# A change to a kernel

A Trainium2 kernel in raw Bass. Each change is traced through the code before it is run; then its result is given, and at the end why.

## The inputs

From the reference program:

~~~python
kernel_name = 'mk_gnn_resnorm_d1_gnn_r16_bf87d7'
_drawn_inputs = setup_inputs
def setup_inputs(seed: int=0):
    np.random.seed(seed)
    _w = jnp.asarray
    def _rec_inputs():
        import jax
        import jax.numpy as jnp
        _gk = jax.random.key(seed)
        x = 0.0002542 + 0.9999 * jax.random.normal(jax.random.fold_in(_gk, 1), (6250, 128), jnp.float32)
        src = jax.random.randint(jax.random.fold_in(_gk, 2), (100000,), 0, 6250, jnp.int32)
        dst = jnp.minimum((6250 * jax.random.uniform(jax.random.fold_in(_gk, 3), (100000,)) ** 2.0).astype(jnp.int32), 99999)
        _o = jnp.argsort(dst, stable=True)
        src = src[_o]
        dst = dst[_o]
        edge_type_4 = jax.random.randint(jax.random.fold_in(_gk, 12), (100000,), 0, 4, jnp.int32)
        return (x, src, dst, edge_type_4)
    x, src, dst, edge_type_4 = _rec_inputs()
    def _L0_gnn_setup():
        import jax, jax.numpy as jnp
        import numpy as np
        N_NODES = 6250
        N_EDGES = 40000
        D = 128
        N_REL = 4
        N_LAYERS = 3
        def _rgcn_conv(x, edge_index, edge_type, W, root, bias):
            src, dst = (edge_index[0], edge_index[1])
            x_src = x[src]
            out = x @ root + bias
            for r in range(N_REL):
                mask = (edge_type == r).astype(x.dtype)
                s = jax.ops.segment_sum(x_src * mask[:, None], dst, num_segments=N_NODES)
                c = jax.ops.segment_sum(mask, dst, num_segments=N_NODES)
                mean = s / jnp.maximum(c, 1.0)[:, None]
                out = out + mean @ W[r]
            return out
        key = jax.random.key(seed)
        k = jax.random.split(key, 6)
        edge_index = jax.random.randint(k[0], (2, N_EDGES), 0, N_NODES, dtype=jnp.int32)
        edge_type = jax.random.randint(k[1], (N_EDGES,), 0, N_REL, dtype=jnp.int32)
        x_init = jax.random.normal(k[2], (N_NODES, D), dtype=jnp.float32)
        scale = 1.0 / np.sqrt(D)
        weights = jax.random.normal(k[3], (N_LAYERS, N_REL, D, D), dtype=jnp.float32) * scale
        roots = jax.random.normal(k[4], (N_LAYERS, D, D), dtype=jnp.float32) * scale
        biases = jax.random.normal(k[5], (N_LAYERS, D), dtype=jnp.float32) * 0.01
        return {'edge_index': edge_index, 'edge_type': edge_type, 'x_init': x_init, 'weights': weights, 'roots': roots, 'biases': biases}
    _L0_gnn_all = _L0_gnn_setup()
    _L0_gnn_in = {k: v for k, v in _L0_gnn_all.items() if k in ('weights', 'roots', 'biases')}
    del _L0_gnn_all
    return {'x': x, 'src': src, 'dst': dst, 'edge_type_4': edge_type_4, 'L0_gnn_weights': _L0_gnn_in['weights'], 'L0_gnn_roots': _L0_gnn_in['roots'], 'L0_gnn_biases': _L0_gnn_in['biases']}
def setup_inputs(seed=0):
    import zlib
    import numpy as np
    out = dict(_drawn_inputs(seed))
    spreads = {}
    factors = {'L0_gnn_biases': 7.639}
    for name, (base, spread) in spreads.items():
        noise = np.random.default_rng([zlib.crc32(name.encode()), seed]).standard_normal(out[name].shape)
        drawn = base * np.exp(spread * noise) if base else spread * noise
        out[name] = jnp.asarray(drawn.astype(out[name].dtype))
    for name, factor in factors.items():
        out[name] = (out[name] * factor).astype(out[name].dtype)
    return out
~~~

## The kernel

This version passes the check below. Parts that the changes do not touch are left out, as marked.

~~~python
import math
import numpy as np
import concourse.bass as bass
import concourse.mybir as mybir
from contextlib import ExitStack
F32 = mybir.dt.float32
I32 = mybir.dt.int32
U8 = mybir.dt.uint8
BF16 = mybir.dt.bfloat16
F16 = mybir.dt.float16
ALU = mybir.AluOpType
ACT = mybir.ActivationFunctionType
AX = mybir.AxisListType
P = 128
D = 128
NR = 4
# ... lines 17 to 23 left out
CH = 7
class Plan:
    def __init__(self, N, E):
        self.N, self.E = N, E
# ... lines 28 to 30 left out
        self.NB = NB = -(-N // P)
        node = lambda g: N * (g / NG) ** 2
        self.need = [max(0, int((node(g) - 96) // P)) for g in range(2 * NP)]
        self.win = []
# ... lines 35 to 45 left out
        self.TH = 4 * g
        self.slot0, n = [], 0
        for _, _, c in self.win:
# ... lines 49 to 51 left out
        last = self.win[-1][0]
# ... lines 53 to 57 left out
        self.chunks = [list(range(a, min(a + CH, NB))) for a in range(0, NB, CH)]
        self.phases, cur = [], []
        for w, (a, b, _) in enumerate(self.win):
# ... lines 61 to 67 left out
    pl = Plan(N, E)
    e = np.arange(P, dtype=np.float32)
    base, cap = [], []
    for w, (_, _, c) in enumerate(pl.win):
# ... lines 72 to 85 left out
def schedule(pl, R):
    gather, land = 1.04, 2.5
    sparse = list(range(pl.G1, pl.NG))
    NS, W, NCH = len(sparse), len(pl.win), len(pl.chunks)
    ntile = [min(4, pl.NT - 4 * g) for g in sparse]
    pieces = [(w, g) for w, (a, b, _) in enumerate(pl.win) for g in range(a, b)]
    layers, pools = [], []
    for li in range(NL):
# ... lines 94 to 104 left out
        dense, NX = [], -(-pl.NB // 4)
        if li:
            dense += [("X", b) for b in range(NX)]
        for w in range(W):
            for k in range(NCH):
                if w == 0 and li == 0:
# ... lines 111 to 116 stand in the diff
        late0 = set(late)
        loaded = 0
        def step_pool():
            nonlocal pool
            n = len(arrive)
            can = n < NS and (n < R or n - R < len(eaten))
            at = max(pool, eaten[n - R] if can and n >= R else 0.0)
            hungry = left and len(recorded) - (left[0][1] > pl.win[left[0][0]][0]) < started + 1
# ... lines 125 to 138 left out
        while True:
# ... lines 140 to 146 left out
            nx = dense[0] if dense else None
            if nx and nx[0] == "C" and li == 0 and loaded <= nx[1]:
                nx = None
# ... lines 150 to 171 left out
            elif nx:
                dense.pop(0)
                items.append(nx)
                if nx[0] == "X":
                    pe += 1.2
# ... lines 177 to 185 stand in the diff
                ahead = []
                if n < len(arrive):
                    ahead.append(arrive[n])
                if li == 0 and loaded in recorded:
                    ahead.append(recorded[loaded])
                if ahead and min(ahead) > pe:
                    pe = min(ahead)
# ... lines 193 to 198 left out
        for w in range(W - 1):
            at, to = items.index(("G", w)), items.index(("C", w + 1, 0))
# ... lines 201 to 205 left out
def rgcn_kernel(nc, x, src, dst, typ, weights, roots, biases, c_ident, c_iota, c_tri, c_col, c_valid, c_need,
                c_most, c_iota16, c_bucket, out):
    N, E = x.shape[0], src.shape[0]
    pl = Plan(N, E)
    NP, NG, NT, NB, NSL, TH = pl.NP, pl.NG, pl.NT, pl.NB, pl.NSL, pl.TH
# ... lines 211 to 213 left out
    R = 12
    NS = 3
    YS = 4
    NO = 6
    AS = 3
# ... lines 219 to 221 left out
    W = len(pl.win)
    NCH = len(pl.chunks)
    NX = -(-NB // 4)
# ... lines 225 to 229 left out
    layers, pools = schedule(pl, R)
# ... lines 231 to 237 left out
    for li, items in enumerate(layers):
        for n, it in enumerate(items):
# ... lines 240 to 260 left out
        last = max([n for n, g in enumerate(sparse) if pl.need[g] <= k])
        return acc_of[li, ("S", last)]
    y_no = {(0, k): k for k in range(NB)}
    for li, items in enumerate(layers):
        for it in items:
# ... lines 266 to 268 left out
    for li, items in enumerate(layers):
        for it in items:
            if it[0] in "SG":
                g_of[li, it] = len(g_uses)
                g_uses.append(("s_acc", acc_of[li, it]))
            elif it[0] == "E":
                g_of[li, it] = len(g_uses)
                g_uses.append(("s_rev", y_no[li + 1, it[1]] + 1))
    chunk_no = {}
    for li, items in enumerate(layers):
        for it in items:
            if it[0] == "C":
# ... lines 281 to 293 stand in the diff
        ps = lambda name, shape: ctx.enter_context(nc.psum_tensor(name, shape, F32))
        sem = lambda name: ctx.enter_context(nc.semaphore(name))
        ctx.enter_context(nc.allow_non_contiguous_dma("the biases, one element a partition"))
        Y = [nc.dram_tensor(f"ytab{i}", [NK, D], F32).ap() for i in range(2)]
        acc_dram = nc.dram_tensor("acc_dram", [(NB + 1) * P, D], F32).ap()
        NC = -(-(NK + P) // P)
        cnt_dram = nc.dram_tensor("cnt_dram", [NC * P, 1], F32).ap()
        cf_dram = nc.dram_tensor("cf_dram", [NP, 2 * NR], F32).ap()
        over = max(b - a for a, b, _ in pl.win) * 512
        rec_dram = nc.dram_tensor("rec_dram", [NSL * P + over, 2], F32).ap()
        a_dram = [nc.dram_tensor(f"a_dram{w}", [P, NB * NR * P], F16).ap() for w in range(W)]
        ident, iota, tri = sb("ident", [P, P]), sb("iota", [P, P]), sb("tri", [P, 2, P])
# ... lines 306 to 312 stand in the diff
        carry = sb("carry", [NR, 2, NP + 2])
        cin = sb("cin", [NP, 2, NR])
        chk = sb("chk", [NP, 8])
        viol = sb("viol", [P, 4])
        basew = sb("basew", [P, W + 1])
        starts = [g for g, _, _ in pl.win] + [pl.G1]
        NF = starts[-1] // 2 + 1
        cfirst = sb("cfirst", [NP, 2, NR])
        cfb = sb("cfb", [P, NF, 2, NR])
        delta = sb("delta", [P, W])
# ... lines 323 to 325 left out
        relc, wc, dstc = sb("relc", [P, NT4]), sb("wc", [P, NT4]), sb("dstc", [P, NT4])
        posc = sb("posc", [P, TH], I32)
        recv = sb("recv", [P, TH, 2])
        B = [sb("node0", [P, NW]), sb("node1", [P, NW])]
        wt = sb("wt", [P, NL, NR, D])
        rt = sb("rt", [P, NL, D])
        bt = sb("bt", [P, NL])
# ... lines 333 to 338 stand in the diff
        tot = V[:, 2 * W * NB:3 * W * NB].rearrange("p (w b) -> p w b", b=NB)
        offs = V[:, 3 * W * NB:4 * W * NB].rearrange("p (w b) -> p w b", b=NB)
        assert 3 * TH + 4 * (NP + 2) <= NS * 4 * P
        sv = S[:].rearrange("p s i c -> p (s i c)")
        blk, tmpi, relw = (sv[:, i * TH:(i + 1) * TH] for i in range(3))
        blk, tmpi = blk.bitcast(I32), tmpi.bitcast(I32)
        rowt = sv[0:NR, 3 * TH:3 * TH + 4 * (NP + 2)].rearrange("r (a b c) -> r a b c", a=2, b=2)
        ms, left = V[:, 0:NR * P], V[:, NR * P:3 * NR * P]
        oh = V[:, NR * P:NR * P + NO * (1 + NR) * P // 2].bitcast(BF16).rearrange("p (v c) -> p v c", v=NO)
        ohs, ohk = oh[:, :, 0:P], oh[:, :, P:(1 + NR) * P]
# ... lines 349 to 351 left out
        rs = sb("rs", [P, 4])
        epst = sb("epst", [P, 1])
        xn = ring[:, 0:NB * P].rearrange("p (k f) -> p k f", f=D)
# ... lines 355 to 361 stand in the diff
        valid, a_idx, a_dstf, a_rel, a_w = (row(i) for i in range(5, 10))
        same_p, same_n, mask, fwd, bwd = row(2), row(3), row(4), row(6), row(7)
        sc = U[:, 10 * RW:10 * RW + scn + 1]
        m8 = U[:, 10 * RW + scn + 1:10 * RW + scn + 1 + -(-scn // 4)].bitcast(U8)
        xs = U[:, 0:xw].bitcast(BF16).rearrange("p (s k f) -> p s k f", s=3, f=D)
        aring = U[:, xw:xw + aw].bitcast(F16).rearrange("p (s i c) -> p s i c", s=AS, c=NR * P)
        cinv = U[:, xw + aw:xw + aw + cw].rearrange("p (w c) -> p w c", c=NR * P)
# ... lines 369 to 371 left out
        psY = [ps("psY0", [P, 512]), ps("psY1", [P, 512])]
        psT = [ps("psT0", [P, 512]), ps("psT1", [P, 512])]
        psD, psB = ps("psD", [P, 512]), ps("psB", [P, 512])
# ... lines 375 to 388 stand in the diff
        dview = dst.rearrange("(a e) -> a e", a=1)
        nxt0 = min(7, NB - 2)
        def node_src(li):
# ... lines 392 to 415 left out
        def a_view(w, k):
            ks = pl.chunks[k]
# ... lines 418 to 422 left out
        def sync_engine(e):
            e.dma_start(ident[:], c_ident).then_inc(q["s_c"], 16)
# ... lines 425 to 431 left out
            e.dma_start(iota[:], c_iota).then_inc(q["s_e0"], 16)
# ... lines 433 to 436 left out
            if nf < NB:
                e.dma_start(xn[0:bw[-1], NB - 1, :], x[nf * P:N, :]).then_inc(q["s_x1"], 16)
# ... lines 439 to 443 left out
            for t, c in ((need_t, c_need), (most_t, c_most), (valid, c_valid), (tri, c_tri),
                         (dumpc, c_col), (iota16, c_iota16)):
                e.dma_start(t if t is valid else t[:], c).then_inc(q["s_e1"], 16)
# ... lines 447 to 451 left out
            e.wait_ge(q["s_rf"], 1)
            e.dma_start(rec_dram[0:NSL * P, :].rearrange("(p c) a -> p (c a)", p=P), recs[:].rearrange("p c a -> p (c a)")).then_inc(q["s_pf"], 16)
# ... lines 454 to 457 left out
        def z_plan():
            total = [0] * NZ
            for b, ks in enumerate(lasts):
                parts = 1 if (bw[ks[-1]] == P or len(ks) == 1) else 2
# ... lines 462 to 467 left out
        def z_parts(ks):
            full = [k for k in ks if bw[k] == P]
            parts = [(0, len(full), P)] if full else []
            if len(full) < len(ks):
                parts.append((len(full), len(ks), bw[ks[-1]]))
            return parts
        def node_rows(t, k0, m, rr):
            if rr == P:
                return t[P * k0:P * (k0 + m), :].rearrange("(k p) f -> p k f", p=P)
            return t[P * k0:P * k0 + rr, :].rearrange("(k p) f -> p k f", k=1)
        def sp_fast(e):
            def load_chunk(li, w, k):
                cc = chunk_no[li, ("C", w, k)]
                e.wait_ge(q["s_dn"], cc - AS + 1)
                e.wait_ge(s_as[cc % AS], 16 * (cc // AS))
                e.dma_start(aring[:, cc % AS, 0:len(pl.chunks[k]), :], a_view(w, k)).then_inc(s_as[cc % AS], 16)
            order = [(w, k) for w in range(W) for k in range(NCH)]
# ... lines 485 to 494 stand in the diff
                    if li == 1:
                        for s in range(AS):
                            e.wait_ge(s_as[s], 16 * len(range(s, W * NCH, AS)))
# ... lines 498 to 500 left out
                def z_load(b):
                    ks = lasts[b]
                    if b >= NZ:
                        e.wait_ge(s_z[b % NZ], z_uses[b - NZ][1])
                    for a, c, rr in z_parts(ks):
                        e.dma_start(zx[0:rr, b % NZ, a:c, :], node_rows(x, ks[a], c - a, rr)).then_inc(s_z[b % NZ], 16)
# ... lines 507 to 510 left out
                for it in items:
                    if it[0] == "R":
                        w = it[1]
                        c = pl.win[w][2]
                        e.wait_ge(s_sc[w], 16 * 4 * (pl.win[w][1] - pl.win[w][0]))
                        lo = pl.slot0[w]
                        e.dma_start(recs[:, lo:lo + NB * c, :].rearrange("p (i c) a -> p i (c a)", c=c),
                                    rec_dram[lo * P:(lo + NB * c) * P, :].rearrange("(i p c) a -> p i (c a)", p=P, c=c)
# ... lines 519 to 527 stand in the diff
                        if li == 0:
                            i = pl.chunks[k][-1]
                            e.wait_ge(q["s_tA"], t_uses[t_of[li, it, i]][1])
                            e.dma_start(a_view(w, k), aring[:, cc % AS, 0:len(pl.chunks[k]), :]).then_inc(s_as[cc % AS], 16)
                        else:
                            at = w * NCH + k + 2
                            if at < len(order):
                                load_chunk(li, *order[at])
                    elif it[0] == "E":
                        store_y(e, li + 1, it[1])
                    elif it[0] == "L":
# ... lines 539 to 541 left out
                        for a, c, rr in z_parts(it[1]):
                            e.dma_start(node_rows(out, it[1][a], c - a, rr), zx[0:rr, b % NZ, a:c, :]).then_inc(s_z[b % NZ], 16)
# ... lines 544 to 556 left out
        for li in range(NL):
# ... lines 558 to 563 left out
        def gather(e, li, s):
# ... lines 565 to 567 left out
            for i, t in enumerate(tiles[sparse[s]]):
                m = rows_of[t]
                at = (n % R) * 512 + i * P
# ... lines 571 to 590 left out
        def pool_part(e, li, what):
# ... lines 592 to 594 left out
            _, w, g = what
            e.wait_ge(q["s_pos"], [i for i, p in enumerate(pl.phases) if w in p][0] + 1)
# ... lines 597 to 605 left out
        def pe_block(e, li, k):
            n = y_no[li, k]
            src_b, _ = node_src(li)
# ... lines 609 to 645 left out
        def tensor_engine(e):
            def xt(k):
# ... lines 648 to 650 left out
                if k == nxt0:
                    e.wait_ge(q["s_x1"], 16 * (1 + (N % P > 0)))
                t_free(e, k)
                e.transpose(psT[k % 2][:, 0:bw[k]], xn[0:bw[k], k, :], ident[0:bw[k], 0:bw[k]]).then_inc(q["s_st"], 1)
# ... lines 655 to 690 left out
        def pe_fast(e):
# ... lines 692 to 695 left out
            for li, items in enumerate(layers):
                src_b, acc_b = node_src(li)
                for pos, it in enumerate(items):
                    if it[0] == "S":
# ... lines 700 to 704 left out
                        for i, t in enumerate(tiles[g]):
                            m = rows_of[t]
                            at = (n % R) * 512 + i * P
# ... lines 708 to 712 left out
                    elif it[0] == "X" and li:
                        u = t_of[li, it]
                        t_free(e, u)
                        ks = range(4 * it[1], min(4 * it[1] + 4, NB))
                        e.wait_ge(q["s_xt"], li * NB)
                        for j, k in enumerate(ks):
                            last = e.transpose(psT[u % 2][0:bw[k], j * D:(j + 1) * D],
                                               src_b[:, P * k:P * k + bw[k]], ident[:])
# ... lines 721 to 726 stand in the diff
                        o = g_bank(e, g_of[li, it])
                        for r in range(NR):
                            last = e.matmul(o, wt[:, li, r, :], ms[:, r * P:(r + 1) * P], start=(r == 0), stop=(r == NR - 1))
                        last.then_inc(q["s_fp"], 1)
                    elif it[0] == "L":
                        e.wait_ge(q["s_acc"], acc_at[li, pos])
                        u = t_of[li, it]
                        t_free(e, u)
                        for j, k in enumerate(it[1]):
                            last = e.transpose(psT[u % 2][0:bw[k], j * D:(j + 1) * D],
                                               acc_b[:, P * k:P * k + bw[k]], ident[:])
                        last.then_inc(q["s_fin"], 1)
        def pe_chunk(e, li, it):
            _, w, kc = it
            cc = chunk_no[li, it]
            slot = cc % AS
            ks = pl.chunks[kc]
# ... lines 744 to 753 stand in the diff
                e.wait_ge(q["s_xw"], ks[-1] // 4 + 1)
            bank = psD if li == 0 else psC[f % 2]
            def dense(i):
                m = bw[i]
# ... lines 758 to 764 stand in the diff
                    last.then_inc(q["s_dn"], 1)
            if li:
                e.wait_ge(s_as[slot], 16 * (cc // AS + 1))
            for i in ks:
                if li == 0:
# ... lines 770 to 779 stand in the diff
                    dense(i)
            if li == 0:
                dense(ks[-1])
        def act_out(e, li, k):
            n = y_no[li, k]
            _, dst_b = node_src(li)
# ... lines 786 to 804 left out
        def act_fast(e):
            first_e = [it for it in layers[0] if it[0] == "E"][0]
            e.wait_ge(q["s_v"], 8 + len(pl.phases))
            e.dma_start(cf_dram, cfirst[:].rearrange("p h r -> p (h r)")).then_inc(q["s_cf"], 16)
            e.wait_ge(q["s_cf"], 16)
            e.dma_start(cfb[:].rearrange("p g h r -> p (g h r)"),
                        cf_dram[0:NF, :].rearrange("(a g) c -> a (g c)", a=1).to_broadcast([P, NF * 2 * NR])
                        ).then_inc(q["s_cf"], 16)
            lb = 0
            for li, items in enumerate(layers):
                started = set()
                if li:
                    e.wait_ge(q["s_xw"], NX)
                for pos, it in enumerate(items):
                    if li == 0 and it == first_e:
                        e.wait_ge(q["s_xw"], NX)
                    if it[0] == "E":
# ... lines 822 to 826 left out
                        for j, k in enumerate(run):
                            e.wait_ge(q["s_acc"], added(li, pos + j))
# ... lines 829 to 833 left out
                    elif it[0] == "X":
                        def first(it):
                            if it not in started:
# ... lines 837 to 839 left out
                                last.then_inc(q["s_xa"], 1)
# ... lines 841 to 844 left out
                        e.wait_ge(q["s_xv"], n + 1)
                        for a, c, rr, o, s_in, t_in in x_parts(e, li, it, None):
                            last = e.activation(o(1), t_in, ACT.Copy)
                        last.then_inc(q["s_xc"], 1)
                    elif it[0] == "C" and li == 0:
                        _, w, kc = it
                        cc = chunk_no[li, it]
                        slot = cc % AS
                        c = pl.win[w][2]
                        if cc == 0:
                            e.wait_ge(q["s_tev"], 4)
                        if cc >= AS:
                            e.wait_ge(s_as[slot], 16 * (cc // AS))
# ... lines 858 to 864 stand in the diff
                        e.wait_ge(q["s_sq"], lb + 1)
                        e.activation(sd[:, 0:m], mv[:, 0:m, 1], ACT.Sqrt, bias=epst[:, 0:1]).then_inc(q["s_sd"], 1)
                        lb += 1
        def x_parts(e, li, it, who):
            b = it[1]
            ks = list(range(4 * b, min(4 * b + 4, NB)))
# ... lines 871 to 879 stand in the diff
            found = []
# ... lines 881 to 887 stand in the diff
                              s_in, t1[0:rr, a * P:c * P]))
            return found
        def vector_engine(e):
            done = [0]
            def link(ins):
                done[0] += 1
                ins.then_inc(q["s_v2"], 1)
                e.wait_ge(q["s_v2"], done[0])
            def ready():
                e.sem_inc(q["s_v"], 1)
            def cols(c, nth):
                e.wait_ge(q["s_tp"], nth + 1)
                cv = c[:].rearrange("p (t q) -> p q t", q=8)
                for hh in range(2):
                    last = e.tensor_copy(cv[:, 4 * hh:4 * hh + 4, :],
                                         psC[hh][:, 0:4 * NP].rearrange("p (q t) -> p q t", q=4))
                last.then_inc(q["s_tev"], 1)
            taken = [0]
            def small_there():
                taken[0] += 1
# ... lines 908 to 914 stand in the diff
            e.memset(mv[:], 1.0)
            e.memset(B[0][:, N:NW], 0.0)
            link(e.memset(B[1][:, N:NW], 0.0))
            e.wait_ge(q["s_e0"], N_E0)
            link(e.scalar_tensor_tensor(a_idx, a_src, float(NR), a_typ, ALU.mult, ALU.add))
# ... lines 920 to 924 left out
            def rank(i):
# ... lines 926 to 934 left out
                before = sc[:, 0:NB * n].rearrange("p (b t) -> p b t", t=n)
# ... lines 936 to 956 left out
                if i == 0:
                    small_there()
                    e.tensor_copy(basew[:], psGR[:, 400:400 + W + 1]).then_inc(q["s_sm"], 1)
# ... lines 960 to 966 left out
                for w in ws:
                    a, b = 4 * pl.win[w][0] - c0, 4 * pl.win[w][1] - c0
                    link(e.tensor_tensor(before[:, :, a:b], before[:, :, a:b],
                                         offs[:, w, :].unsqueeze(2).to_broadcast([P, NB, b - a]), ALU.add))
                link(e.tensor_tensor(before, before, m3, ALU.mult))
                link(e.tensor_reduce(relw[:, c0:c1], sc[:, 0:NB * n].rearrange("p (b t) -> p t b", t=n), AX.X, ALU.add))
                link(e.tensor_copy(posc[:, c0:c1], relw[:, c0:c1]))
                if i == 0:
                    records()
                e.sem_inc(q["s_pos"], 1)
# ... lines 977 to 982 stand in the diff
                link(e.tensor_tensor(delta[:], basew[:, 1:W + 1], basew[:, 0:W], ALU.subtract))
                for w, (a, b, _) in enumerate(pl.win):
                    link(e.tensor_scalar(relw[:, 4 * a:4 * b], dstc[:, 4 * a:4 * b], basew[:, w:w + 1], None, ALU.subtract))
                link(e.scalar_tensor_tensor(recv[:, :, 1], recv[:, :, 1], float(P), relw[:], ALU.mult, ALU.add))
                link(e.tensor_reduce(viol[:, 1:2], relw[:], AX.X, ALU.max))
                link(e.tensor_scalar(viol[:, 1:2], viol[:, 1:2], float(P - 1), None, ALU.is_gt))
# ... lines 989 to 1051 left out
        def dve_fast(e):
            done = [0]
            def link(ins):
                done[0] += 1
                ins.then_inc(q["s_v3"], 1)
                e.wait_ge(q["s_v3"], done[0])
# ... lines 1058 to 1066 left out
            def add(li, it, g, s_part, count):
                _, b = node_src(li)
                v = e.value_load(base_ap[0:1, base_col(g):base_col(g) + 1], min_val=0, max_val=NW - P)
                n = acc_of[li, it]
                e.wait_ge(q["s_rev"], (li + 1) * NB)
                e.wait_ge(q[s_part], count)
                if n > 1:
# ... lines 1074 to 1102 stand in the diff
            def last_stage(b, it):
                ks = it[1]
                z = zx[:, b % NZ]
                u = t_of[NL - 1, it]
                e.wait_ge(q["s_fin"], b + 1)
                e.wait_ge(s_z[b % NZ], z_uses[b][0])
                for a, c, rr in z_parts(ks):
                    last = e.tensor_tensor(z[0:rr, a:c, :], psT[u % 2][0:rr, a * D:c * D].rearrange("p (k f) -> p k f", f=D),
# ... lines 1111 to 1121 left out
            def last_stage2(b, it):
                ks = it[1]
                z = zx[:, b % NZ]
                e.wait_ge(q["s_sd"], b + 1)
                link(e.reciprocal(rs[:, 0:len(ks)], sd[:, 0:len(ks)]))
                for j, k in enumerate(ks):
                    rr = bw[k]
                    last = e.tensor_scalar(z[0:rr, j, :], z[0:rr, j, :], mv[0:rr, j, 0:1], rs[0:rr, j:j + 1],
                                           ALU.subtract, ALU.mult)
# ... lines 1131 to 1137 stand in the diff
                for pos, it in enumerate(items):
                    if pending and it[0] != "C":
                        last_stage2(*pending)
                        pending = None
                    if it[0] == "S":
                        n = li * NSG + it[1]
                        if n + 2 < NN:
                            build(n + 2)
                        if li == 0:
# ... lines 1147 to 1153 stand in the diff
                            if it not in split:
                                split.add(it)
                                m = x_no[li, it]
                                parts = x_parts(e, li, it, "DVE")
                                e.wait_ge(q["s_xa"], m + 1)
                                if m > 1:
                                    e.wait_ge(q["s_xw"], m - 1)
                                for a, c, rr, o, s_in, t_in in parts:
                                    last = e.tensor_tensor(t_in, s_in, o(0), ALU.subtract)
                                last.then_inc(q["s_xv"], 1)
# ... lines 1164 to 1166 left out
                        e.wait_ge(q["s_xv"], n + 1)
                        e.wait_ge(q["s_xc"], n + 1)
                        for a, c, rr, o, s_in, t_in in x_parts(e, li, it, None):
                            last = e.tensor_tensor(o(2), t_in, o(1), ALU.subtract)
                        last.then_inc(q["s_xw"], 1)
                    elif it[0] == "F":
                        w = it[1]
# ... lines 1174 to 1202 stand in the diff
                    elif it[0] == "L":
                        last_stage(lb, it)
                        pending = (lb, it)
                        lb += 1
            if pending:
                last_stage2(*pending)
# ... lines 1209 to 1315 left out
        def general(e, name):
            token = {n: q["t" + n] for n in ("SP", "PE", "ACT", "DVE", "POOL")}
            def emit(items, i, follows):
                for n, item in enumerate(items):
# ... lines 1320 to 1335 left out
                    if dma:
# ... lines 1337 to 1342 left out
                        if to is not None:
                            e.sem_inc(token[to[0]], 1)
                    elif to is not None:
                        ins.then_inc(token[to[0]], 1)
            if name == "DVE":
# ... lines 1348 to 1352 left out
                e.wait_ge(s_sc[0], 16 * 4 * (pl.win[0][1] - pl.win[0][0]))
# ... lines 1354 to 1356 left out
                e.sem_inc(token["DVE"], 1)
# ... lines 1358 to 1365 left out
def kernel(**inputs):
# ... lines 1367 to 1372 left out
    for name, a in given.items():
        arrays[f"in_{name}"] = a
        args.append(nc.dram_tensor(f"in_{name}", a.shape, mybir.dt.from_np(a.dtype), kind="ExternalInput").ap())
# ... lines 1376 to 1379 left out
~~~

## The check

Each version is built for the chip and then run in the instruction-level simulator with its race detector on. The run must end, and the outputs must be finite and agree with the reference within bounds. A version can fail by a data race, a semaphore race, a deadlock, NaN or inf, wrong values, a read of memory that it has not written, or a refusal by the build. The simulator fills memory that was never written with NaN and refuses most reads of bytes that still belong to an earlier tile.

## Change 1, to the kernel above

~~~diff
--- before.py
+++ after.py
@@ -111,6 +111,10 @@
                     got = sum(it[0] == "X" for it in dense)
                     dense += [("X", b) for b in range(got, pl.chunks[k][-1] // 4 + 1)]
                 dense.append(("C", w, k))
+                if li == 0 and k == max(0, NCH - 3):
+                    dense.append(("N", w))
+                if li == 0 and k == max(0, NCH - 2):
+                    dense.append(("M", w))
             dense += [("F", w), ("G", w)]
         started = 0
         done, late = pl.KH, list(range(pl.KH))
@@ -177,9 +181,11 @@
                 elif nx[0] == "C":
                     started = max(started, nx[1] + 1)
                     c = pl.win[nx[1]][2]
-                    pe += len(pl.chunks[nx[2]]) * (0.66 + (0.24 + 0.22 * c if li == 0 else 0))
-                elif nx[0] == "F":
+                    pe += len(pl.chunks[nx[2]]) * (0.66 + (0.08 + 0.22 * c if li == 0 else 0))
+                elif nx[0] in "FM":
                     pe += 0.5
+                elif nx[0] == "N":
+                    pass
                 else:
                     pe += 1.0
             elif n < NS or dense:
@@ -281,13 +287,20 @@
                 chunk_no[li, it] = len(chunk_no)
     x_no = {(li, ("X", b)): li * NX + b for li in range(NL) for b in range(NX)}
     f_no = {(li, ("F", w)): li * W + w for li in range(NL) for w in range(W)}
-    tile_no, v = {}, 0
+    pairs, first_of, of_block = [], {}, {}
     for it in layers[0]:
         if it[0] == "C":
-            for i in pl.chunks[it[2]]:
-                for c in range(pl.win[it[1]][2]):
-                    tile_no[it, i, c] = v
-                    v += 1
+            _, w, k = it
+            a, b, c = pl.win[w]
+            first_of[it] = len(pairs)
+            blocks = pl.chunks[max(0, NCH - 3)][-1] + 1
+            for i in pl.chunks[k]:
+                of_block[w, i] = len(pairs)
+                pairs += [("A", w, i, j) for j in range(c)]
+                n = 4 * (b - a)
+                if i < blocks:
+                    pairs += [("N", w, t, None) for t in range(4 * a + n * i // blocks, 4 * a + n * (i + 1) // blocks)]
+            first_of[it, "end"] = len(pairs)
     ctx = ExitStack()
     with ctx:
         sb = lambda name, shape, dt=F32: ctx.enter_context(nc.sbuf_tensor(name, shape, dt))
@@ -306,7 +319,6 @@
         lower, upper = tri[:, 0, :], tri[:, 1, :]
         dumpc = sb("dumpc", [P, 2])
         iota16 = sb("iota16", [P, NR * P], F16)
-        ones16 = sb("ones16", [P, P], F16)
         onesf = sb("onesf", [P, P])
         need_t, most_t = sb("need_t", [NP, 2]), sb("most_t", [NP, 2])
         ends = sb("ends", [NP, 2, 2, NR])
@@ -333,6 +345,8 @@
         ring = sb("ring", [P, max(R * 512, NB * P)])
         S = sb("S", [P, NS, 4, P])
         yst = sb("yst", [P, YS, NR * D])
+        tmask = sb("tmask", [P, TH, NR], BF16)
+        cn = sb("cn", [NR, P])
         recs = sb("recs", [P, NSL, 2])
         V = sb("V", [P, max(4 * W * NB, NR * P + NO * (1 + NR) * P // 2, 3 * NR * P)])
         bucket = V[:, 0:2 * W * NB].rearrange("p (a b) -> p a b", a=2)
@@ -355,7 +369,7 @@
         zx = yst[:].rearrange("p s (j f) -> p s j f", f=D)
         scn = NB * pl.SCW
         early = 10 * RW + scn + 1 + -(-scn // 4)
-        xw, aw, cw = 3 * NB * P // 2, AS * CH * NR * P // 2, max(W, 8) * NR * P
+        xw, aw, cw = 3 * NB * P // 2, AS * CH * NR * P // 2, W * NR * P
         U = sb("U", [P, max(early, xw + aw + cw)])
         row = lambda i, dt=F32: U[0:NP, i * RW:(i + 1) * RW].bitcast(dt)
         a_dst, a_typ, a_prev, a_next, a_src = (row(i, I32) for i in range(5))
@@ -375,14 +389,14 @@
         psC = [psD, psB]
         names = ("s_e0 s_e1 s_e2 s_c s_x0 s_x1 s_w0 s_w1 s_fill s_v s_tp s_tev s_fl s_br s_small s_sm s_st s_xt "
                  "s_ym s_rm s_yev s_rev s_tA s_tV s_S s_pe s_acc s_fin s_sq s_sd s_no s_v2 s_v3 s_pos s_pf "
-                 "s_rl s_bd s_oh s_dn s_fd s_fp s_xa s_xv s_xl s_dead tSP tPE tACT tDVE tPOOL gd gp s_cf s_rf s_fr s_xc s_xw").split()
+                 "s_rl s_bd s_oh s_dn s_fd s_fp s_xa s_xv s_xl s_dead tSP tPE tACT tDVE tPOOL gd gp s_cf s_rf s_xc s_xw s_n1 s_n2 s_n3").split()
         q = {n: sem(n) for n in names}
         s_ring = [sem(f"s_ring{i}") for i in range(R)]
         s_yd = [sem(f"s_yd{i}") for i in range(YS)]
         s_as = [sem(f"s_as{i}") for i in range(AS)]
         s_z = [sem(f"s_z{i}") for i in range(NZ)]
         s_sc = [sem(f"s_sc{w}") for w in range(W)]
-        s_xs = [sem(f"s_xs{i}") for i in range(8)]
+        s_xs = [sem(f"s_xs{i}") for i in range(W)]
         block = ctx.enter_context(nc.Block())
         base_ap = brow[:].rearrange("a h p -> a (h p)")
         base_col = lambda g: (g % 2) * NP + g // 2
@@ -485,10 +499,10 @@
             def x_load(b):
                 ks = list(range(4 * b, min(4 * b + 4, NB)))
                 for a, c, rr in z_parts(ks):
-                    e.dma_start(cinv[0:rr, b % 8, a * P:c * P].rearrange("p (k f) -> p k f", f=D),
-                                node_rows(x, ks[a], c - a, rr)).then_inc(s_xs[b % 8], 16)
+                    e.dma_start(cinv[0:rr, b % W, a * P:c * P].rearrange("p (k f) -> p k f", f=D),
+                                node_rows(x, ks[a], c - a, rr)).then_inc(s_xs[b % W], 16)
             e.wait_ge(q["s_tev"], 4)
-            for b in range(min(8, NX)):
+            for b in range(min(W, NX)):
                 x_load(b)
             for li, items in enumerate(layers):
                 if li:
@@ -519,9 +533,9 @@
                                     ).then_inc(q["s_rl"], 16)
                         e.wait_ge(q["s_rl"], 16 * (w + 1))
                     elif it[0] == "X" and li == 0:
-                        if it[1] + 8 < NX:
+                        if it[1] + W < NX:
                             e.wait_ge(q["s_xw"], it[1] + 1)
-                            x_load(it[1] + 8)
+                            x_load(it[1] + W)
                     elif it[0] == "C":
                         _, w, k = it
                         cc = chunk_no[li, it]
@@ -721,6 +735,12 @@
                         last.then_inc(q["s_st"], 1)
                     elif it[0] == "C":
                         pe_chunk(e, li, it)
+                    elif it[0] == "M":
+                        e.wait_ge(q["s_n1"], it[1] + 1)
+                        for r in range(NR):
+                            last = e.matmul(psB[:, r * P:(r + 1) * P], ident[0:NR, r:r + 1].to_broadcast([NR, P]), cn[:],
+                                            start=True, stop=True)
+                        last.then_inc(q["s_n2"], 1)
                     elif it[0] == "G":
                         f = f_no[li, ("F", it[1])]
                         e.wait_ge(q["s_fd"], f + 1)
@@ -744,10 +764,7 @@
             c = pl.win[w][2]
             f = f_no[li, ("F", w)]
             if kc == 0:
-                if li == 0:
-                    e.wait_ge(q["s_fr"], f)
-                else:
-                    e.wait_ge(q["s_fd"], f - 1 if f > W + 1 else W)
+                e.wait_ge(q["s_fd"], f if f < W else max(W, f - 1))
                 if li:
                     e.wait_ge(q["s_xw"], NX * (li + 1))
             if f == 0:
@@ -758,7 +775,6 @@
                 a = aring[0:m, slot, i - ks[0], :]
                 if li == 0:
                     e.wait_ge(q["s_tA"], t_uses[t_of[li, it, i]][1])
-                    e.matmul(psB[:], ones16[0:m, :], a, start=(i == 0), stop=(i == NB - 1))
                 for s in range(3):
                     last = e.matmul(bank[:], xs[0:m, s, i, :], a, start=(i == 0 and s == 0), stop=(i == NB - 1 and s == 2))
                 if i == ks[-1]:
@@ -770,10 +786,19 @@
                     u = t_of[li, it, i]
                     t_free(e, u)
                     for j in range(c):
-                        v = tile_no[it, i, j]
+                        v = of_block[w, i] + j
                         e.wait_ge(q["s_oh"], v + 1)
                         e.matmul(psT[u % 2][:], ohs[:, v % NO, :], ohk[:, v % NO, :], start=(j == 0),
                                  stop=(j == c - 1)).then_inc(q["s_bd"], 1)
+                    v = of_block[w, i] + c
+                    if i == 0:
+                        e.wait_ge(q["s_n3"], w)
+                    while v < len(pairs) and pairs[v][0:2] == ("N", w):
+                        t = pairs[v][2]
+                        e.wait_ge(q["s_oh"], v + 1)
+                        e.matmul(psB[0:NR, 0:P], tmask[:, t, :], ohs[:, v % NO, :], start=(t == 4 * pl.win[w][0]),
+                                 stop=(t == 4 * pl.win[w][1] - 1)).then_inc(q["s_bd"], 1)
+                        v += 1
                     if i > ks[0]:
                         dense(i - 1)
                 else:
@@ -858,7 +883,7 @@
                             e.wait_ge(q["s_dn"], cc - AS + 1)
                         for i in pl.chunks[kc]:
                             u = t_of[li, it, i]
-                            e.wait_ge(q["s_bd"], tile_no[it, i, c - 1] + 1)
+                            e.wait_ge(q["s_bd"], of_block[w, i] + c)
                             e.activation(aring[:, slot, i - pl.chunks[kc][0], :], psT[u % 2][:], ACT.Copy).then_inc(q["s_tA"], 1)
                     elif it[0] == "L":
                         m = len(it[1])
@@ -871,9 +896,9 @@
             if who:
                 if li == 0:
                     parts = len(z_parts(ks))
-                    before = sum(len(z_parts(list(range(4 * c, min(4 * c + 4, NB))))) for c in range(b % 8, b, 8))
+                    before = sum(len(z_parts(list(range(4 * c, min(4 * c + 4, NB))))) for c in range(b % W, b, W))
                     e.wait_ge(q["s_tev"], 4)
-                    e.wait_ge(s_xs[b % 8], 16 * (before + parts))
+                    e.wait_ge(s_xs[b % W], 16 * (before + parts))
                 else:
                     e.wait_ge(q["s_st"], NB + (li - 1) * NX + b + 1)
                     e.wait_ge(q["s_dn"], li * W * NCH)
@@ -881,7 +906,7 @@
             t1 = yst[:, b % 2, :] if li == 0 else left[:, (b % 2) * 4 * P:(b % 2 + 1) * 4 * P]
             for a, c, rr in z_parts(ks):
                 if li == 0:
-                    s_in = cinv[0:rr, b % 8, a * P:c * P]
+                    s_in = cinv[0:rr, b % W, a * P:c * P]
                 else:
                     s_in = psT[t_of[li, it] % 2][0:rr, a * P:c * P]
                 found.append((a, c, rr, lambda s, a=a, c=c, rr=rr: xs[0:rr, s, ks[a]:ks[a] + c - a, :].rearrange("p k f -> p (k f)"),
@@ -908,7 +933,6 @@
                 e.wait_ge(q["s_small"], taken[0])
             e.memset(recs[:], -1.0).then_inc(q["s_rf"], 1)
             e.memset(onesf[:], 1.0)
-            e.memset(ones16[:], 1.0)
             e.memset(epst[:], EPS)
             e.memset(carry[:], 0.0)
             e.memset(viol[:], 0.0)
@@ -977,6 +1001,8 @@
             def records():
                 link(e.tensor_scalar(tmpi[:], idxc[:, 0:TH], 3, None, ALU.bitwise_and))
                 link(e.tensor_copy(recv[:, :, 1], tmpi[:]))
+                for r in range(NR):
+                    link(e.tensor_scalar(tmask[:, :, r], tmpi[:], float(r), None, ALU.is_equal))
                 link(e.tensor_scalar(tmpi[:], idxc[:, 0:TH], 2, P - 1, ALU.arith_shift_right, ALU.bitwise_and))
                 link(e.tensor_copy(recv[:, :, 0], tmpi[:]))
                 e.wait_ge(q["s_sm"], 1)
@@ -1074,29 +1100,28 @@
                     e.wait_ge(q["s_acc"], n - 1)
                 w = b[:, bass.ds(v, P)]
                 e.tensor_tensor(w, w, part[g_of[li, it] % 2], ALU.add).then_inc(q["s_acc"], 1)
-            pairs = [(it, i, j) for it in layers[0] if it[0] == "C"
-                     for i in pl.chunks[it[2]] for j in range(pl.win[it[1]][2])]
-            first_of = {}
-            for v, (it, i, j) in enumerate(pairs):
-                first_of.setdefault(it, v)
             built = [0]
             def onehots(upto):
                 while built[0] < min(upto, len(pairs)):
                     v = built[0]
-                    (_, w, kc), i, j = pairs[v]
+                    kind, w, i, j = pairs[v]
                     if v == first_of["C", w, 0]:
                         e.wait_ge(q["s_rl"], 16 * (w + 1))
                     if v >= NO:
                         e.wait_ge(q["s_bd"], v - NO + 1)
-                    at = pl.slot0[w] + i * pl.win[w][2] + j
-                    e.tensor_scalar(ohs[:, v % NO, :], iota16[:, 0:P], recs[:, at, 0:1], None, ALU.is_equal)
-                    e.tensor_scalar(ohk[:, v % NO, :], iota16[:], recs[:, at, 1:2], None, ALU.is_equal).then_inc(q["s_oh"], 1)
+                    if kind == "A":
+                        at = pl.slot0[w] + i * pl.win[w][2] + j
+                        e.tensor_scalar(ohs[:, v % NO, :], iota16[:, 0:P], recs[:, at, 0:1], None, ALU.is_equal)
+                        last = e.tensor_scalar(ohk[:, v % NO, :], iota16[:], recs[:, at, 1:2], None, ALU.is_equal)
+                    else:
+                        last = e.tensor_scalar(ohs[:, v % NO, :], iota16[:, 0:P], basew[:, w:w + 1], dstc[:, i:i + 1],
+                                               ALU.add, ALU.is_equal)
+                    last.then_inc(q["s_oh"], 1)
                     built[0] += 1
             def ahead(pos):
                 for it in layers[0][pos:]:
                     if it[0] == "C":
-                        if it[2]:
-                            onehots(first_of[it] + NO)
+                        onehots(first_of[it] + NO)
                         return
                     if it[0] == "R":
                         return
@@ -1131,7 +1156,9 @@
                 last.then_inc(q["s_no"], 1)
             build(0)
             build(1)
-            lb, pending = 0, None
+            def invert(w):
+                link(e.reciprocal(cinv[:, w, :], cinv[:, w, :]))
+            lb, pending, uninverted = 0, None, None
             y_stored(e, 0)
             for li, items in enumerate(layers):
                 split = set()
@@ -1147,7 +1174,35 @@
                             ahead(pos)
                         add(li, it, sparse[it[1]], "s_pe", n + 1)
                     elif it[0] == "C" and li == 0:
-                        onehots(first_of[it] + len(pl.chunks[it[2]]) * pl.win[it[1]][2])
+                        if uninverted is not None:
+                            onehots((first_of[it] + first_of[it, "end"]) // 2)
+                            invert(uninverted)
+                            uninverted = None
+                        onehots(first_of[it, "end"])
+                    elif it[0] == "N":
+                        w = it[1]
+                        ahead(pos)
+                        e.wait_ge(q["s_bd"], max(v for v, p in enumerate(pairs) if p[0:2] == ("N", w)) + 1)
+                        if w:
+                            e.wait_ge(q["s_n2"], w)
+                        e.tensor_copy(cn[:], psB[0:NR, 0:P]).then_inc(q["s_n1"], 1)
+                    elif it[0] == "M":
+                        w = it[1]
+                        ahead(pos)
+                        e.wait_ge(q["s_xw"], NX)
+                        e.wait_ge(q["s_cf"], 32)
+                        cv = cinv[:, w, :].rearrange("p (r d) -> p r d", r=NR)
+                        for r in range(NR):
+                            g = starts[w + 1]
+                            last = e.tensor_scalar(cv[:, r, :], iota[:], delta[:, w:w + 1],
+                                                   cfb[:, g // 2, g % 2, r:r + 1], ALU.is_equal, ALU.mult)
+                        link(last)
+                        g = starts[w]
+                        link(e.tensor_tensor(cv[:, :, 0], cv[:, :, 0], cfb[:, g // 2, g % 2, :], ALU.max))
+                        e.wait_ge(q["s_n2"], w + 1)
+                        link(e.scalar_tensor_tensor(cinv[:, w, :], psB[:], 1.0, cinv[:, w, :], ALU.max, ALU.max))
+                        e.sem_inc(q["s_n3"], 1)
+                        uninverted = w
                     elif it[0] == "X":
                         n = x_no[li, it]
                         def first(it):
@@ -1174,29 +1229,14 @@
                         f = f_no[li, it]
                         if li == 0:
                             ahead(pos)
-                        if li == 0:
-                            e.wait_ge(q["s_cf"], 32)
-                            cv = cinv[:, w, :].rearrange("p (r d) -> p r d", r=NR)
-                            for r in range(NR):
-                                g = starts[w + 1]
-                                last = e.tensor_scalar(cv[:, r, :], iota[:], delta[:, w:w + 1],
-                                                       cfb[:, g // 2, g % 2, r:r + 1], ALU.is_equal, ALU.mult)
-                            link(last)
-                            g = starts[w]
-                            link(e.tensor_tensor(cv[:, :, 0], cv[:, :, 0], cfb[:, g // 2, g % 2, :], ALU.max))
-                            e.wait_ge(q["s_dn"], chunk_no[li, ("C", w, NCH - 1)] + 1)
-                            if f:
-                                e.wait_ge(q["s_fp"], f)
-                            link(e.scalar_tensor_tensor(cinv[:, w, :], psB[:], 1.0, cinv[:, w, :], ALU.max, ALU.max))
-                            link(e.tensor_copy(ms[:], psD[:]))
-                            e.sem_inc(q["s_fr"], 1)
-                            link(e.reciprocal(cinv[:, w, :], cinv[:, w, :]))
-                            e.tensor_tensor(ms[:], ms[:], cinv[:, w, :], ALU.mult).then_inc(q["s_fd"], 1)
-                        else:
-                            e.wait_ge(q["s_dn"], chunk_no[li, ("C", w, NCH - 1)] + 1)
-                            if f:
-                                e.wait_ge(q["s_fp"], f)
-                            e.tensor_tensor(ms[:], psC[f % 2][:], cinv[:, w, :], ALU.mult).then_inc(q["s_fd"], 1)
+                        if uninverted is not None:
+                            invert(uninverted)
+                            uninverted = None
+                        e.wait_ge(q["s_dn"], chunk_no[li, ("C", w, NCH - 1)] + 1)
+                        if f:
+                            e.wait_ge(q["s_fp"], f)
+                        bank = psD if li == 0 else psC[f % 2]
+                        e.tensor_tensor(ms[:], bank[:], cinv[:, w, :], ALU.mult).then_inc(q["s_fd"], 1)
                     elif it[0] == "G":
                         w = it[1]
                         add(li, it, pl.win[w][0], "s_fp", f_no[li, ("F", w)] + 1)
~~~

### Trace

1. The diff, hunk by hunk.
 - `schedule`: layer 0 gains items `("N", w)` after chunk `NCH - 3` and `("M", w)` after chunk `NCH - 2`. Their costs change too.
 - `tile_no` becomes `pairs`, `first_of`, `of_block`. N pairs are mixed with A pairs, and both are counted by `s_oh` and `s_bd`.
 - `ones16` goes. `tmask` [P, TH, 4] bf16 and `cn` [4, 128] f32 arrive.
 - `cinv` and `s_xs` shrink from 8 (or `max(W, 8)`) slots to W; the x loads and `x_parts` use `b % W`.
 - `s_fr` goes; `s_n1`, `s_n2`, `s_n3` arrive.
 - PE: item M makes four matmuls into `psB`; N matmuls go into `psB[0:NR, 0:P]`; the ones matmul goes; the `s_fd` wait at chunk 0 changes.
 - ACT: the `s_bd` target uses `of_block`.
 - DVE: `tmask` writes; `onehots` with two kinds; `ahead` without its guard; handlers for N and M; `invert`; a shorter F.

2. Item positions. N = 6250 gives NB = 49 (48 full blocks and one of 106 rows). CH = 7 gives NCH = 7, with chunks 0..6, 7..13, 14..20, 21..27, 28..34, 35..41, 42..48. NX = ceil(49/4) = 13. So N follows chunk 4 and M follows chunk 5. `blocks = pl.chunks[4][-1] + 1` = 35.

3. The N pairs. For block i the t range runs from `4*a + n*i//35` to `4*a + n*(i+1)//35`. At i = 0 it starts at 4a, and at i = 34 it ends at 4a + n = 4b. Each t occurs once, all in chunks 0 to 4. The PE walks `v = of_block[w, i] + c` while the pair is an N of the same window, so its order equals the DVE's. Each A and each N matmul increments `s_bd` once, so `v - NO + 1` still names the occupant of slot `v % 6`. This closes.

4. Operands of the N matmul. `tmask[:, t, :]` is bf16 [128, 4] and `ohs` is bf16 [128, 128], so the output is [4, 128] in `psB`. `tmask` is written in `records()` from `tmpi` before the shift overwrites `tmpi`, each write linked. The pass over `dstc` with `ALU.add, ALU.is_equal` tests iota + basew == dst; both pointer scalars are F32, and the Trainium skill's Vector engine page asks two [P, 1] scalars to share a dtype. Legal.

5. Could interleaved groups destroy the count in `psB`? The A matmuls write `psT` and the dense ones write `psD`. In layer 0 the only start in `psB` between t = 4a and 4b - 1 is the first. The Trainium skill's PSUM page limits a first matmul's clearing to its own bank and quadrants. No printed clash.

6. Hand-over of `psB`. DVE item N waits for `s_bd` past the window's last N pair, copies to `cn` and increments `s_n1`. PE item M waits `s_n1 >= w + 1`, writes four column ranges and increments `s_n2`. Each of the four matmuls is a complete group, so a later start clears bits without harming earlier data. The result is `cn[r, d]` on every partition, as `ident[0:4, r]` selects row r. DVE reads it after `s_n2 >= w + 1` and then increments `s_n3`; the next window's first N matmul waits `s_n3 >= w`. `cn` reuse waits `s_n2 >= w`. Ordered.

7. Is every wait of the DVE's M reachable? Its handler has:
 `e.wait_ge(q["s_xw"], NX)`.
 The wait has a purpose: x loads of layer 0 live in `cinv[:, b % W]`, which M overwrites. The value is 13. The printed increment of `s_xw` is in the DVE's own X handler: `last = e.tensor_tensor(o(2), t_in, o(1), ALU.subtract)` and `last.then_inc(q["s_xw"], 1)`, once per X item.

8. How many X items stand before M(0)? For w = 0, li = 0 each chunk is preceded by
 `dense += [("X", b) for b in range(got, pl.chunks[k][-1] // 4 + 1)]`.
 - k = 0: 6//4 + 1 = 2, so X0 and X1.
 - k = 4: 34//4 + 1 = 9 in all.
 - k = 5: 41//4 + 1 = 11 in all, so X0 to X10.
 - M(0) is appended right after C(0, 5).
 - k = 6: 48//4 + 1 = 13, so X11 and X12 come after M(0).
 At M(0) the DVE has incremented `s_xw` 11 times and waits for 13.

9. Could X11 or X12 have been finished by look-ahead? The nested `first(it)` may run early for a later X. Its printed end is `last.then_inc(q["s_xv"], 1)`, not `s_xw`. The third part, which increments `s_xw`, sits in the X item itself. So a look-ahead raises `s_xv` only.

10. Could the schedule move M or the X items? The dense branch does `dense.pop(0)` and `items.append(nx)`, keeping the order of `dense`. The later loop printed as `at, to = items.index(("G", w)), items.index(("C", w + 1, 0))` concerns G; its body is left out, as are some branches of the while loop. No printed line moves an X ahead of an M.

11. Could another engine release the wait? PE at C(0, 6) waits `s_xw` >= 48//4 + 1 = 13 itself. ACT's X handler consumes `s_xv` and increments `s_xa` and `s_xc`. SP at X waits `s_xw >= it[1] + 1` before loading. None of these printed handlers increments `s_xw`. The DVE queue is strict FIFO by the Trainium skill's tensor engine page, so its own X11 behind the wait never starts. The DVE stands at M(0) for ever; PE and the others then run out of work behind it.

12. Was this safe before? The old code wrote `cinv[:, w, :]` in F, after C(0, 6) and so after all 13 X items. Bringing the inverse forward to M put the write and its new wait ahead of the last two. For NB = 49 the 11 against 13 is arithmetic, not timing.

13. Remaining places. `ahead` at chunk 0 may call `onehots` early, but it returns at an unpassed R and otherwise waits `s_rl`, which that R's load raises. In layer 0 the PE's `e.wait_ge(q["s_fd"], f if f < W else max(W, f - 1))` needs F(w - 1), an earlier DVE item in `dense`. `s_fr` has no printed user left. The space change depends on W and TH, whose totals cannot be formed here.

14. Weighing. The `psB` and `cn` hand-overs and the pair ring close. The one fault is certain on every schedule in which `dense` order holds: the DVE's M(0) waits for an `s_xw` of 13 that only its own later X11 and X12 complete. No wrong value can reach an output, since layer 0 never ends. The forecast is a hang.

Verdict before the run: it deadlocks (chance of passing: 5 in 100).

### Result

The version deadlocked.

~~~text
DeadlockException: Deadlock detected!
simulate(): machine quiescent with 7 timeline(s) still parked — deadlock:
  Core 0: DVE waits for an instruction of its own.
  The program has branches, so an instruction said to be still to come may never run.
  Core 0: DVE is stuck at I-22399 (EventSemaphore, just before kernel.py:1197): s_xw (Sem155) is 11 and must be >= 13. DVE I-22423 (TensorTensor, kernel.py:1225) would add 1, but comes 16 instructions after this wait, on the same engine; 27 more instructions would add to it.
  Core 0: ACT is stuck at I-19378 (Activation, kernel.py:872): s_xv (Sem142) is 11 and must be >= 12. DVE I-22415 (TensorTensor, kernel.py:1217) would add 1, but comes 11 instructions after I-22399, where DVE is stuck; 27 more instructions would add to it.
  Core 0: PE is stuck at I-9324 (EventSemaphore, just before kernel.py:791): s_xw (Sem155) is 11 and must be >= 13. DVE I-22423 (TensorTensor, kernel.py:1225) would add 1, but comes 16 instructions after I-22399, where DVE is stuck; 27 more instructions would add to it.
  Core 0: PL is stuck at I-3059 (RegisterMove, just before kernel.py:585): s_pe (Sem125) is 14 and must be >= 15. PE I-9406 (Matmult, kernel.py:722) would add 1, but comes 53 instructions after I-9324, where PE is stuck; 369 more instructions would add to it.
  Core 0: SP is stuck at I-232 (DMACopy, kernel.py:545): s_tA (Sem122) is 91 and must be >= 98. ACT I-19384 (Activation, kernel.py:887) would add 1, but comes 3 instructions after I-19378, where ACT is stuck; 300 more instructions would add to it.
~~~

## Trying a fix

Steps 7, 8 and 11 found this fault: DVE's own `s_xw` is 11 at M(0), below 13, and its X11 and X12 stand behind. ACT at `s_xv` 11 and PE at `s_xw` 11 follow. A repair must queue all X items before M.

~~~diff
--- before.py
+++ after.py
@@ -115,4 +115,6 @@
                     dense.append(("N", w))
                 if li == 0 and k == max(0, NCH - 2):
+                    got = sum(it[0] == "X" for it in dense)
+                    dense += [("X", b) for b in range(got, NX)]
                     dense.append(("M", w))
             dense += [("F", w), ("G", w)]
~~~

After C(0, 5) the list becomes X11, X12, M(0), C(0, 6), so `s_xw` reaches 13 before M(0) waits. The waits and the early inverse stay. Later windows already count 13 X items and add none, and chunk 6 adds none twice. No memory or semaphore is added. The remaining risk is a fault beyond M(0) that the hang hid, such as in the `psB` hand-over, the mixed pair ring or the unguarded `ahead`; those read as closed. Chance of passing: 77 in 100.

The patched version passed the check.

The run confirms that with X11 and X12 ahead of M(0) layer 0 ends and the hand-overs of `psB` and `cn` hold in the simulator; the patched version was not run on a chip. The patch cures the fault: the wait for 13 stays and can be met. It gives up only the place of M(0) ahead of X11 and X12. The word "must" before the patch was too strong: a repair could also move the write of `cinv` and its wait back into F. Appending M in chunk 6, between its X items and its C, would give the same order.

## Why change 1 failed

A wait in an engine's in-order list can be met by that engine's own increments only if they stand before it. `s_xw` is raised only in the DVE's X handler. The wait is there because the x loads of layer 0 are held in `cinv`; strictly, M(w) needs only the X items whose loads use slot w, and the full count covers them all. The passing kernel wrote `cinv[:, w, :]` in F, after chunk 6 and so after every X item. By the Trainium skill VectorE's queue is strict FIFO, so the chip would hang too.

The trace in hindsight. The forecast of the trace was right, and steps 7 and 8 decided it. ACT's wait shows that no look-ahead for X11 had run: step 9 agrees with the printed code, but this run did not put it to the test. Step 10 rested partly on left-out branches of the scheduling loop; the message settles the point for M(0). Step 5 leaned on printed lines only, and the patched version, which keeps the `psB` and `cn` hand-over, shows that it holds in the simulator.

To carry over. When a wait is moved earlier in an in-order engine's item list, count the increments that can come without anything behind the new place, with the real block and chunk numbers. The engine's own increments behind it do not count, nor do those of another engine that depend on them.
